# A change to a kernel

A Trainium2 kernel in raw Bass. Each change is traced through the code before it is run; then its result is given, and at the end why.

## The inputs

From the reference program:

~~~python
kernel_name = 'mk_decoder_preln_d1_seqx_r8_756cb6'
~~~

The reference program's inputs, by name, type and shape:

~~~text
x: float32 [4, 256, 256]
ctx_1024: float32 [4, 256, 128]
L0_attn_Wq: float32 [256, 2048]
L0_attn_Wk: float32 [256, 2048]
L0_attn_Wv: float32 [256, 2048]
L0_attn_Wb: float32 [256, 16]
L0_attn_bb: float32 [16]
L0_attn_Wg: float32 [256, 2048]
L0_attn_Wo: float32 [2048, 256]
L0_attn_qconv_w: float32 [2048, 4]
L0_attn_qconv_b: float32 [2048]
L0_attn_kconv_w: float32 [2048, 4]
L0_attn_kconv_b: float32 [2048]
L0_attn_qn_w: float32 [128]
L0_attn_qn_b: float32 [128]
L0_attn_kn_w: float32 [128]
L0_attn_kn_b: float32 [128]
L0_xattn_Wq: float32 [128, 128]
L0_xattn_bq: float32 [128]
L0_xattn_Wk: float32 [128, 128]
L0_xattn_bk: float32 [128]
L0_ffn_gate_weight: float32 [16, 256]
L0_ffn_e_score_correction_bias: float32 [16]
L0_ffn_gate_w: float32 [16, 128, 256]
L0_ffn_up_w: float32 [16, 128, 256]
L0_ffn_down_w: float32 [16, 256, 128]
L0_ffn_sh_gate_w: float32 [256, 256]
L0_ffn_sh_up_w: float32 [256, 256]
L0_ffn_sh_down_w: float32 [256, 256]
~~~

## The kernel

This version passes the check below. Parts that the changes do not touch are left out, as marked.

~~~python
import math
from contextlib import ExitStack
import concourse.bass as bass
from concourse import mybir
F32 = mybir.dt.float32
F32R = mybir.dt.float32r
I32 = mybir.dt.int32
ALU = mybir.AluOpType
ACT = mybir.ActivationFunctionType
AX = mybir.AxisListType
P = 128
B, L, D = 4, 256, 256
T = B * L
TT = T // P
KT = D // P
N = 512
NCH = T // N
BPC = N // L
H = 16
G = 4
# ... lines 21 to 40 left out
    n = G * g + k if isinstance(g, int) else None
    if n is not None and n < 2:
        return 2 + 8 * n
    return g * (C_HEAD * G) + (C_HEAD * k - 2)
def c_project(g, k):
    last = isinstance(g, int) and G * g + k == H - 1
    return c_values(g, k) + (0 if last else 2)
def c_scores(g, k):
    first = isinstance(g, int) and G * g + k < 2
    return c_project(g, k) + (0 if first else 2)
def c_outputs(g, k):
    return c_scores(g, k) + B
def head(g, k):
    return (g + k // G if k // G else g), k % G
def has(g, k):
# ... lines 56 to 61 stand in the diff
    def __init__(self, eng, sem, body=0):
        self.eng, self.sem, self.n, self.g, self.body = eng, sem, 0, 0, body
    def did(self, ins):
        ins.then_inc(self.sem, 1)
        self.n += 1
        return self.n
    def after(self, n):
        if self.n and n:
            self.eng.wait_ge(self.sem, self.g * self.body + n)
    def enter(self, g):
        self.g, self.start = g, self.n
    def leave(self, rounds):
        assert self.n - self.start == self.body, (self.n - self.start, self.body)
        self.g, self.n = 0, self.n + self.body * (rounds - 1)
def decoder_layer(nc, x_in, ctx_in, xw_in, xb_in, wb_in, bb_in, w_in, prm_in, wv_in, wo_in,
# ... lines 77 to 80 left out
    with ctx:
        def sb(name, cols, dt=F32, parts=P):
            return ctx.enter_context(nc.sbuf_tensor(name, [parts, cols], dt))
        def sem(name):
            return ctx.enter_context(nc.semaphore(name))
# ... lines 86 to 92 left out
        beta_tok = sb("beta_tok", TT * H)
# ... lines 94 to 129 left out
        wb = gate[:, 0:KT * H]
# ... lines 131 to 142 left out
        more, same, before, tile_start = (raw[:, i * RT:(i + 1) * RT] for i in range(4))
# ... lines 144 to 151 left out
        wb_hi, wb_lo = act_hi[:, 0:KT * H], act_lo[:, 0:KT * H]
        def two(n, c):
            return slice(n % 2 * T + c * N, n % 2 * T + (c + 1) * N)
        def e_bank(n, c, j):
            return bank[6 + j] if isinstance(n, int) and n == 2 and c == 0 else e_ring[2 * c + j]
# ... lines 157 to 168 left out
        bank = [ctx.enter_context(nc.psum_tensor(f"bank{i}", [P, N], F32)) for i in range(8)]
        a_ring, t_ring, c_ring = bank[0:2], bank[2:6], bank[6:8]
        e_ring, y_acc = bank[0:4], bank[4:8]
        p_acc = bank[2:6]
        mix_acc = bank[4:8]
        energy = (bank[0], bank[1], bank[4], bank[7])
# ... lines 175 to 197 left out
        ln_rstd, ln_norm_act, ln_norm_dve = sem("ln_rstd"), sem("ln_norm_act"), sem("ln_norm_dve")
        small_split = sem("small_split")
# ... lines 200 to 204 left out
        b_full, b_ready, b_tok_full, b_tok_ready = (
            sem("b_full"), sem("b_ready"), sem("b_tok_full"), sem("b_tok_ready"))
        b_lo_ready, r_lo_ready = sem("b_lo_ready"), sem("r_lo_ready")
# ... lines 208 to 218 left out
        def _(sp):
# ... lines 220 to 225 left out
            sp.dma_start(wb, wb_in).then_inc(ld["beta"], 16)
# ... lines 227 to 267 left out
            def step(g, k):
                n = G * g + k if isinstance(g, int) else None
                if n is None or n + 2 < H:
                    load_params(g, k + 2)
                if k % 2 == 0:
                    if n is None or n + 2 < H:
                        if n != 0:
                            sp.wait_ge(wv_lo_ready, g * 2 + k // 2)
                        load_values(g * 2 + (k // 2 + 1), (k // 2 + 1) % 2)
                    load_projection(g * 2 + k // 2)
                load_weights(g, k + 3)
                if n is None or n + 1 < H:
                    load_obet(g, k + 1)
# ... lines 281 to 333 left out
        def _(pool):
            def split_low(g, k):
# ... lines 336 to 340 left out
                nc.gpsimd.tensor_tensor(w_lo[:, w], w_raw[:, w], w_hi[:, w].bitcast(F32),
                                        ALU.subtract).then_inc(w_lo_ready, 1)
            def low_values(pair, s):
                w = slice(s * N, (s + 1) * N)
                pool.wait_ge(wv_hi_ready, pair + 1)
                nc.gpsimd.tensor_tensor(wv_lo[:, w], wv_raw[:, w], wv_hi[:, w].bitcast(F32),
                                        ALU.subtract).then_inc(wv_lo_ready, 1)
            def last_tap(g, k, some):
                for u in some:
                    pool.wait_ge(taps_done, units(g, k, 4, u + 1))
                    y = conv_of[k % 2][:, u * N:(u + 1) * N].rearrange("p (b t) -> p b t", b=BPC)[:, :, TAPS - 1:L]
                    r = tap0[:, u * N:(u + 1) * N].rearrange("p (b t) -> p b t", b=BPC)[:, :, 0:L - TAPS + 1]
                    nc.gpsimd.tensor_tensor(y, r, y, ALU.add).then_inc(conv_done, 1)
            def gated_low(g, k, c):
                cc = slice(k % G * T + c * N, k % G * T + (c + 1) * N)
                pool.wait_ge(gated_hi_ready, units(g, k, NCH, c + 1))
                nc.gpsimd.tensor_tensor(gated_lo[:, cc], gated[:, c * N:(c + 1) * N], gated_hi[:, cc].bitcast(F32),
                                        ALU.subtract).then_inc(gated_lo_ready, 1)
            def low_projection(pair, s):
                w = slice(s * 2 * D, (s + 1) * 2 * D)
# ... lines 361 to 367 stand in the diff
            low_values(0, 0)
            last_tap(0, 0, (2, 3))
            def low_shared(g, k):
                if k % 2:
                    if has(g, k):
                        low_projection(g * 2 + k // 2, k // 2 % 2)
                elif has(g, k + 2):
                    low_values(g * 2 + (k // 2 + 1), (k // 2 + 1) % 2)
            last_tap(0, 1, (0,))
            split_low(0, 2)
            def step(g, k):
                pool.wait_ge(rstd_ready, units(g, k, 1, 1))
                if has(g, k - 1):
                    gated_low(*head(g, k - 1), 0)
                if has(g, k + 1):
                    last_tap(*head(g, k + 1), (1,))
                    last_tap(*head(g, k + 1), (2,))
                low_shared(g, k)
                if has(g, k + 1):
                    last_tap(*head(g, k + 1), (3,))
                if has(g, k - 1):
                    gated_low(*head(g, k - 1), 1)
                if has(g, k + 2):
                    last_tap(*head(g, k + 2), (0,))
                if has(g, k + 1):
                    split_low(*head(g, k + 3))
# ... lines 394 to 402 left out
            def gate_up_low(n, s):
                w = slice(s * 3 * D, s * 3 * D + 2 * D)
                pool.wait_ge(w_hi_ready, n + H)
                nc.gpsimd.tensor_tensor(w_lo[:, w], w_raw[:, w], w_hi[:, w].bitcast(F32),
                                        ALU.subtract).then_inc(w_lo_ready, 1)
            def down_low(n, s):
                w = slice(s * 3 * D + 2 * D, (s + 1) * 3 * D)
                pool.wait_ge(down_hi_ready, n - 4)
                nc.gpsimd.tensor_tensor(w_lo[:, w], w_raw[:, w], w_hi[:, w].bitcast(F32),
                                        ALU.subtract).then_inc(down_lo_ready, 1)
            def early_low(n):
                hi, lo = early(n)
                s = 1 - n % 2
                pool.wait_ge(w_hi_ready, n + H)
                nc.gpsimd.tensor_tensor(lo, w_raw[:, s * 3 * D:(s + 1) * 3 * D], hi.bitcast(F32),
                                        ALU.subtract).then_inc(w_lo_ready, 1)
            def weigh(n, m, s, c):
                pool.wait_ge(u_prod, n * NCH + (c + 1 - NCH))
                if not (isinstance(n, int) and n < 5):
                    pool.wait_ge(e_hi, n * NCH + (c + 1 - 3 * NCH))
                    pool.wait_ge(e_lo, n * NCH + (c + 1 - 3 * NCH))
# ... lines 424 to 430 stand in the diff
            gate_up_low(5, 0)
            gate_up_low(6, 1)
            def step(n, m, s, up=True, down=True):
                pool.wait_ge(ld_route[s], n * 8 - (1 + s) * 8)
                weigh(n, m, s, 0)
                if up:
                    gate_up_low(n + 1, 1 - s)
                weigh(n, m, s, 1)
                if down:
                    down_low(n, s)
            step(3, 3, 0, False, False)
            step(4, 4, 1, False, False)
            step(5, 5, 0, False)
            step(6, 6, 1)
            for r in range(E_ROUTED // 2 - 3):
                for s in range(2):
                    step(r * 2 + (7 + s), 7 + s, s)
            step(E_ALL - 1, E_ALL - 1, 0)
            step(E_ALL, E_ALL, 1, False)
        @block.scalar
# ... lines 451 to 457 stand in the diff
            def half_out(i, c, dst):
                for kt in range(KT):
                    act.wait_ge(ln_full, (NCH * i + c) * KT + kt + 1)
                    nc.scalar.activation(dst[:, kt * T + c * N:kt * T + (c + 1) * N],
                                         bank[2 * c + kt][:, :], ACT.Copy).then_inc(ln_out, 1)
            def context_out(u):
                act.wait_ge(x_qk_full, u + 1)
                nc.scalar.activation(attT[:, u * N:(u + 1) * N], bank[4 + u][:, :], ACT.Identity,
                                     bias=xb[:, u // NCH:u // NCH + 1]).then_inc(x_qk_ready, 1)
            act.wait_ge(zeros_ready, 1)
            nc.scalar.activation(small[:, 0:1], dmask[:, P:P + 1], ACT.Sigmoid)
            act.wait_ge(ld["beta"], 32)
            nc.scalar.activation(wb_hi, wb, ACT.Copy).then_inc(small_split, 1)
            def high(g, k):
                s = k % 2
                w = slice(s * 3 * D, (s + 1) * 3 * D)
                act.wait_ge(ld_w[s], uses(g, k, 2) * 16)
                if not (isinstance(g, int) and G * g + k < 2):
                    act.wait_ge(a_full, units(g, k - 1, 6))
                nc.scalar.activation(w_hi[:, w], w_raw[:, w], ACT.Copy).then_inc(w_hi_ready, 1)
# ... lines 478 to 484 left out
            def first_taps(g, k, some):
                act.wait_ge(ld_prm[k % G], uses(g, k, G) * 16)
                for u in some:
                    act.wait_ge(a_full, units(g, k, 6, u + 1))
                    if not (isinstance(g, int) and G * g + k < 1):
                        act.wait_ge(conv_done, units(g, k - 1, 4, u + 1))
                    if not (isinstance(g, int) and G * g + k < 2):
                        act.wait_ge(t_full, units(g, k - 2, 8, u + 1))
                    o = (k % G) * 2 * PRM + (u // NCH) * PRM
                    nc.scalar.activation(conv_of[k % 2][:, u * N:(u + 1) * N], a_ring[u % 2][:, :], ACT.Identity,
                                         scale=prm[:, o + 3:o + 4], bias=prm[:, o + 4:o + 5])
                    nc.scalar.activation(tap0[:, u * N:(u + 1) * N], a_ring[u % 2][:, :], ACT.Copy,
                                         scale=prm[:, o:o + 1]).then_inc(a_copied, 1)
            def gates(g, k, some):
                if isinstance(g, int) and G * g + k == 1:
                    act.wait_ge(ld["obet_rows"], 16)
                for c in some:
                    act.wait_ge(a_full, units(g, k, 6, 4 + c + 1))
                    if not (isinstance(g, int) and G * g + k < G - 1):
                        act.wait_ge(c_full, c_scores(g, k - G + 1) + B)
                    nc.scalar.activation(gate[:, (k % G) * T + c * N:(k % G) * T + (c + 1) * N],
                                         a_ring[c % 2][:, :], ACT.Silu).then_inc(gate_drained, 1)
            def silu(g, k, some):
                for u in some:
                    act.wait_ge(conv_done, units(g, k, 4, u + 1))
                    c = conv_of[k % 2][:, u * N:(u + 1) * N]
                    nc.scalar.activation(c, c, ACT.Silu).then_inc(silu_done, 1)
            def normalise(g, k, some):
                act.wait_ge(rstd_ready, units(g, k, 1, 1))
                for u in some:
                    act.wait_ge(t_full, units(g, k, 8, u + 1))
                    if not (isinstance(g, int) and G * g + k < 1):
                        act.wait_ge(t_full, units(g, k - 1, 8, 4 + u + 1))
                    for i in range(G):
                        t = u * G + i
                        ins = nc.scalar.activation(tok[:, t * P:(t + 1) * P], t_ring[u][:, i * P:(i + 1) * P],
                                                   ACT.Identity, scale=rstd[:, t:t + 1], bias=nmr[:, t:t + 1])
                    ins.then_inc(t_drained, 1)
            def affine(g, k, some):
                for u in some:
                    o = (k % G) * 2 * PRM + (u // NCH) * PRM + TAPS + 1
                    n = LAST_OUT[u] if (g, k) == (NG - 1, G - 1) else u + 1
                    act.wait_ge(t_full, units(g, k, 8, 4 + n))
                    if not (isinstance(g, int) and G * g + k < 1):
                        act.wait_ge(c_full, c_scores(g, k - 1) + B)
                    nc.scalar.activation(qk[:, u * N:(u + 1) * N], t_ring[u][:, :], ACT.Identity,
                                         scale=prm[:, o:o + 1], bias=prm[:, o + 1:o + 2]).then_inc(t_drained, 1)
            def gated_high(g, k, c):
                cc = slice(k % G * T + c * N, k % G * T + (c + 1) * N)
                act.wait_ge(c_drained, c_outputs(g, k) + (c + 1))
                nc.scalar.activation(gated_hi[:, cc], gated[:, c * N:(c + 1) * N],
                                     ACT.Copy).then_inc(gated_hi_ready, 1)
            def high_projection(pair, s):
# ... lines 538 to 565 stand in the diff
                elif has(g, k + 2):
                    high_values(g, k)
            def context_exp(some):
                for t in some:
                    act.wait_ge(x_max, 2 * (t // 2) + 2)
                    nc.scalar.activation(att[:, t * L:(t + 1) * L],
                                         energy[t // 2][:, (t % 2) * L:(t % 2 + 1) * L], ACT.Exp,
                                         bias=small[:, t:t + 1],
                                         accum_out=small[:, TT + t:TT + t + 1]).then_inc(x_exp, 1)
            def context_soft(half):
                act.wait_ge(x_recip, half + 1)
                for t in range(half * G, (half + 1) * G):
                    nc.scalar.activation(att[:, t * L:(t + 1) * L], att[:, t * L:(t + 1) * L], ACT.Copy,
                                         scale=small[:, 2 * TT + t:2 * TT + t + 1]).then_inc(x_soft, 1)
            def context_att(half):
                for i, u in enumerate(att_units[2 * half:2 * half + 2], 2 * half):
# ... lines 582 to 593 stand in the diff
                normalise(g, k, (3,))
                affine(g, k, (0,))
                if has(g, k + 1):
                    gates(*head(g, k + 1), (0,))
                affine(g, k, (1,))
                if has(g, k + 1):
                    silu(*head(g, k + 1), (1,))
                    gates(*head(g, k + 1), (1,))
                affine(g, k, (2,))
                affine(g, k, (3,))
# ... lines 604 to 609 stand in the diff
                    gated_high(*head(g, k - 1), 1)
                if has(g, k + 2):
                    first_taps(*head(g, k + 2), (1,))
                if has(g, k + 1):
                    high(*head(g, k + 3))
                if has(g, k + 2):
                    silu(*head(g, k + 2), (0,))
                    first_taps(*head(g, k + 2), (2,))
                    first_taps(*head(g, k + 2), (3,))
                if has(g, k + 1):
                    gated_high(g, k, 0)
            step(0, 0)
            step(0, 1)
            for g in range(NG - 1):
                for k in (2, 3):
# ... lines 625 to 629 left out
            shared_high(g, k)
            normalise(g, k, (0, 1))
            affine(g, k, (0, 2, 1, 3))
# ... lines 633 to 672 left out
            nc.scalar.activation(rw_hi, rw, ACT.Copy).then_inc(small_split, 1)
# ... lines 674 to 692 left out
            def router_scores(c):
                act.wait_ge(r_full, c + 1)
                nc.scalar.activation(scoreT[:, c * N:(c + 1) * N], bank[4 + c][0:E_ROUTED, :],
# ... lines 696 to 699 left out
            nc.scalar.activation(score, bank[4][:, 0:TT * E_ROUTED], ACT.Copy).then_inc(r_tok_ready, 1)
# ... lines 701 to 711 left out
            def step(n, m, s, up=True):
                gate_silu(n, m)
                if up:
                    gate_up_high(n + 1, 1 - s)
                act_high(n, m)
                down_high(n, s)
# ... lines 718 to 730 left out
        def _(dve):
            steps = Steps(dve, dve_step, body=G * 15)
            def norm_factors(tiles, width, first=0):
# ... lines 734 to 736 left out
                dif = steps.did(nc.vector.tensor_tensor(s_dif[:, c], me, mo, ALU.subtract))
# ... lines 738 to 762 left out
                    out=s_t[:, c], in0=s_t[:, c], scalar=-10.0 / 3.0 * third, in1=s_t[:, c],
                    op0=ALU.add, op1=ALU.mult))
                steps.after(a)
                a = steps.did(nc.vector.scalar_tensor_tensor(
                    out=s_y[:, c], in0=s_t[:, c], scalar=15.0 / 8.0, in1=s_y[:, c],
                    op0=ALU.add, op1=ALU.mult))
                square_times(-0.5)
                a = steps.did(nc.vector.scalar_tensor_tensor(
                    out=rstd[:, c], in0=s_t[:, c], scalar=1.5, in1=s_y[:, c],
                    op0=ALU.add, op1=ALU.mult))
                steps.after(a)
                return nc.vector.scalar_tensor_tensor(
                    out=nmr[:, c], in0=s_sum[:, c], scalar=-0.5, in1=rstd[:, c],
                    op0=ALU.mult, op1=ALU.mult)
            def x_stats(t):
# ... lines 778 to 784 stand in the diff
            def half_low(i, c):
                for kt in range(KT):
                    cc = slice(kt * T + c * N, kt * T + (c + 1) * N)
                    dve.wait_ge(ln_out, (NCH * i + c) * KT + kt + 1)
                    nc.vector.tensor_tensor(xT_lo[:, cc], bank[2 * c + kt][:, :], xT_hi[:, cc].bitcast(F32),
                                            ALU.subtract).then_inc(ln_split, 1)
            nc.vector.memset(dmask[:, :], 0.0).then_inc(zeros_ready, 1)
            nc.vector.memset(obetT, 0.0).then_inc(zeros_ready, 1)
            for t in range(TT):
                dve.wait_ge(ld_x[t // G], 16)
                ins = x_stats(t)
            steps.after(steps.did(ins))
# ... lines 797 to 802 stand in the diff
            for b in range(B):
# ... lines 804 to 813 stand in the diff
                    nc.vector.tensor_reduce(small[:, t:t + 1], energy[e][:, (t % 2) * L:(t % 2 + 1) * L],
                                            op=ALU.max, axis=AX.X, negate=True).then_inc(x_max, 1)
            def context_recip(half):
                dve.wait_ge(x_exp, G * (half + 1))
                t = slice(G * half, G * (half + 1))
                nc.vector.reciprocal(small[:, 2 * TT:3 * TT][:, t], small[:, TT:2 * TT][:, t]).then_inc(x_recip, 1)
            bt_v = beta_tok[:, :].rearrange("p (t h) -> p t h", t=TT)
            def scale_values(at, h, s, units, first=0):
                for i, u in enumerate(units, first):
                    dve.wait_ge(c_full, at + (i + 1))
                    o = s * TT * PW + u * N
                    nc.vector.tensor_tensor(
                        values[:, o:o + N].rearrange("p (t h c) -> p t h c", t=2, h=2),
                        c_ring[i % 2][:, :].rearrange("p (t h c) -> p t h c", t=2, h=2),
                        bt_v[:, 2 * u:2 * u + 2, bass.ds(h, 2)].unsqueeze(3).broadcast_to([P, 2, 2, P]),
# ... lines 829 to 835 left out
            def head_stats(g, k, some):
                for u in some:
                    dve.wait_ge(t_full, units(g, k, 8, u + 1))
                    for i in range(G):
                        t = u * G + i
                        ins = nc.vector.bn_stats(stats[:, 6 * t:6 * t + 6], t_ring[u][:, i * P:(i + 1) * P])
                    if u == 2 * NCH - 1:
                        ins.then_inc(stats_ready, 1)
            def head_factors(g, k):
                if not (isinstance(g, int) and G * g + k < 1):
                    dve.wait_ge(t_drained, units(g, k - 1, 8, 4))
                dve.wait_ge(stats_ready, units(g, k, 1, 1))
                norm_factors(2 * TT, P).then_inc(rstd_ready, 1)
            def taps(g, k, u):
                o = (k % G) * 2 * PRM + (u // NCH) * PRM
                dve.wait_ge(ld_prm[k % G], uses(g, k, G) * 16)
                dve.wait_ge(a_copied, units(g, k, 4, u + 1))
                for back in (1, 2):
                    y = conv_of[k % 2][:, u * N:(u + 1) * N].rearrange("p (b t) -> p b t", b=BPC)[:, :, back:L]
                    r = a_ring[u % 2][:, :].rearrange("p (b t) -> p b t", b=BPC)[:, :, 0:L - back]
                    ins = nc.vector.scalar_tensor_tensor(
                        out=y, in0=r, scalar=prm[:, o + 3 - back:o + 4 - back], in1=y,
                        op0=ALU.mult, op1=ALU.add)
                    if back == 1:
                        steps.after(steps.did(ins))
                    else:
                        ins.then_inc(taps_done, 1)
# ... lines 863 to 865 left out
                    dve.wait_ge(c_full, c_scores(g, k) + (b + 1))
                    bb_ = slice(b * DW, (b + 1) * DW)
                    nc.vector.tensor_tensor(probs[:, bb_], c_ring[b % 2][:, 0:DW], decay[:, bb_],
                                            ALU.mult).then_inc(c_drained, 1)
            def gated_out(g, k, c):
                dve.wait_ge(gate_drained, units(g, k, NCH, NCH))
                dve.wait_ge(c_full, c_outputs(g, k) + (c + 1))
                if not (isinstance(g, int) and G * g + k < 1):
                    dve.wait_ge(gated_lo_ready, units(g, k, NCH, c - 1))
                nc.vector.tensor_tensor(gated[:, c * N:(c + 1) * N], c_ring[c % 2][:, :],
                                        gate[:, k * T + c * N:k * T + (c + 1) * N],
                                        ALU.mult).then_inc(c_drained, 1)
            def add_projection(at, i, u):
                dve.wait_ge(c_full, at + (i + 1))
                xs = x[:, u * N:(u + 1) * N]
# ... lines 881 to 886 stand in the diff
            ob = obetT.rearrange("h (b c) -> h b c", b=B)
            nc.vector.tensor_scalar(ob[:, :, 1:L], bt[:, :, 1:L], -1.0, 1.0, ALU.mult,
# ... lines 889 to 910 stand in the diff
                    taps(*head(g, k + 1), 2)
                    taps(*head(g, k + 1), 3)
                    scale_unit(g, k, 1)
                head_decay(g, k)
                if has(g, k - 2):
                    add_unit(g, k, 0)
                if has(g, k + 1):
                    head_stats(*head(g, k + 1), (0,))
                if has(g, k - 2):
                    add_unit(g, k, 1)
                if has(g, k + 1):
                    head_stats(*head(g, k + 1), (1,))
                decayed(g, k, (0,))
                decayed(g, k, (1,))
                if has(g, k + 1):
                    head_stats(*head(g, k + 1), (2,))
                decayed(g, k, (2,))
                if has(g, k + 2):
                    taps(*head(g, k + 2), 0)
                decayed(g, k, (3,))
                if has(g, k + 1):
                    head_stats(*head(g, k + 1), (3,))
                if has(g, k + 2):
                    taps(*head(g, k + 2), 1)
                gated_out(g, k, 0)
# ... lines 936 to 944 left out
            head_factors(g, k)
# ... lines 946 to 983 left out
            dve.wait_ge(small_split, 2)
            nc.vector.tensor_tensor(rw_lo, rw, rw_hi.bitcast(F32), ALU.subtract).then_inc(r_lo_ready, 1)
# ... lines 986 to 988 left out
            half_low(2, 0)
# ... lines 990 to 1002 left out
            def act_low(n, m, chunks=range(NCH)):
                for c in chunks:
                    dve.wait_ge(e_hi, n * NCH + (c + 1 - NCH))
                    nc.vector.tensor_tensor(act_lo[:, two(m, c)], weighted(m, c),
                                            act_hi[:, two(m, c)].bitcast(F32),
                                            ALU.subtract).then_inc(e_lo, 1)
            u_times(1, 1, (0,))
            half_low(2, 1)
# ... lines 1011 to 1085 left out
            act_low(6, 6)
            for r in range(E_ROUTED // 2 - 2):
                for s in range(2):
                    u_times(r * 2 + (7 + s), 7 + s)
                    act_low(r * 2 + (7 + s), 7 + s)
            for u in range(TT // 2):
                dve.wait_ge(y_full, u + 1)
                xs = x[:, u * N:(u + 1) * N]
                nc.vector.tensor_tensor(xs, y_acc[u][:, :], xs, ALU.add).then_inc(y_added, 1)
        @block.tensor
        def _(pe):
            def mm(o, l, r, start, stop):
                return nc.tensor.matmul(o, l, r, start=start, stop=stop)
            def mm3(o, l_hi, l_lo, r_hi, r_lo, start, stop, loose=False):
                nc.tensor.matmul(o, l_hi, r_lo, start=start, stop=False, skip_group_check=loose)
# ... lines 1101 to 1108 stand in the diff
                        ins = nc.tensor.transpose(bank[2 * c + kt][:, j * P:(j + 1) * P],
                                                  x_norm[:, t * D + kt * P:t * D + (kt + 1) * P], ident[:, :])
                    ins.then_inc(ln_full, 1)
            def context_qk(u):
                pe.wait_ge(ld["ctx"], 48)
                s, c = divmod(u, NCH)
                mm(bank[4 + u][:, :], xw[:, s * P:(s + 1) * P], ctxT[:, c * N:(c + 1) * N],
                   True, True).then_inc(x_qk_full, 1)
            pe.wait_ge(zeros_ready, 1)
            zeros = dmask[:, :].rearrange("p (b c) -> p b c", b=B)
# ... lines 1119 to 1125 stand in the diff
                half_transpose(0, c)
            def energies(b):
                if b < 2:
                    pe.wait_ge(gate_drained, NCH * (H - 1) + b + 1)
                elif b == 2:
                    pe.wait_ge(t_drained, 8 * (H - 1) + 2 + LAST_OUT[2])
                else:
                    pe.wait_ge(c_drained, c_outputs(NG - 1, G - 1) + 2)
                for t in (2 * b, 2 * b + 1):
                    ins = mm(energy[b][:, (t % 2) * L:(t % 2 + 1) * L], qctx[:, t * P:(t + 1) * P],
                             kctx[:, b * L:(b + 1) * L], True, True)
                ins.then_inc(x_energy, 1)
            def context_weights(c):
                pe.wait_ge(x_soft, G * (c + 1))
                for i in (2 * c, 2 * c + 1):
# ... lines 1141 to 1146 left out
                    for j in range(G):
                        t = c * G + j
                        ins = nc.tensor.transpose(bank[i % 2][:, j * P:(j + 1) * P],
                                                  att[:, t * L + nt * P:t * L + (nt + 1) * P], ident[:, :])
                    ins.then_inc(x_attT_full, 1)
            def beta_logits():
                pe.wait_ge(b_lo_ready, 1)
                for c in range(NCH):
                    for kt in range(KT):
                        w = slice(kt * H, (kt + 1) * H)
                        ins = mm3(bank[2 + c][0:H, :], wb_hi[:, w], wb_lo[:, w],
# ... lines 1158 to 1160 left out
            def beta_tokens():
                pe.wait_ge(b_ready, NCH)
                for t in range(TT):
                    ins = nc.tensor.transpose(bank[2][:, t * H:(t + 1) * H], betaT[:, t * P:(t + 1) * P],
                                              ident[0:H, 0:H])
                ins.then_inc(b_tok_full, 1)
# ... lines 1167 to 1181 left out
            def project_in(g, k, what, chunks=range(NCH)):
                s = k % 2
                if what == 0:
                    pe.wait_ge(w_lo_ready, units(g, k, 1, 1))
                for c in chunks:
                    u = what * NCH + c
                    if u >= 2:
                        pe.wait_ge(taps_done, units(g, k, 4, u - 1))
                    elif not (isinstance(g, int) and G * g + k < 1):
                        pe.wait_ge(gate_drained, units(g, k - 1, NCH, u + 1))
                    for kt in range(KT):
                        o = s * 3 * D + what * D + kt * P
                        ins = mm3(a_ring[c % 2][:, :], w_hi[:, o:o + P], w_lo[:, o:o + P],
                                  xs_(xT_hi, kt, c * N, (c + 1) * N), xs_(xT_lo, kt, c * N, (c + 1) * N),
                                  kt == 0, kt == KT - 1)
                    ins.then_inc(a_full, 1)
            def to_tokens(g, k, some):
                for u in some:
                    pe.wait_ge(silu_done, units(g, k, 4, u + 1))
                    if not (isinstance(g, int) and G * g + k < 1):
                        pe.wait_ge(t_drained, units(g, k, 8, u - 3))
                    for i in range(G):
                        t = u * G + i
                        ins = nc.tensor.transpose(t_ring[u][:, i * P:(i + 1) * P],
                                                  conv_of[k % 2][:, t * P:(t + 1) * P],
                                                  ident[:, :])
                    ins.then_inc(t_full, 1)
            def to_features(g, k, some):
                for u in some:
                    if (g, k) == (NG - 1, G - 1) and u > 1:
                        pe.wait_ge(k_normed, u - 1)
                    else:
                        pe.wait_ge(t_drained, units(g, k, 8, u + 1))
                    for i in range(G):
                        t = u * G + i
                        ins = nc.tensor.transpose(t_ring[u][:, i * P:(i + 1) * P], tok[:, t * P:(t + 1) * P],
                                                  ident[:, :])
                    ins.then_inc(t_full, 1)
# ... lines 1220 to 1266 left out
                    t = 2 * u + j
                    o = p_acc[u][:, j * D:(j + 1) * D]
                    gt, w = slice(hh * T + t * P, hh * T + (t + 1) * P), slice(hh * D, (hh + 1) * D)
                    if h == 0:
                        mm3(o, gated_hi[:, gt], gated_lo[:, gt], wo_hi[:, w], wo_lo[:, w], j == 0, False,
                            loose=True)
                    else:
                        ins = nc.tensor.matmul(o, gated[:, t * P:(t + 1) * P], wo_raw[:, D:2 * D],
                                               start=False, stop=True, skip_group_check=True)
                        if j:
                            ins.then_inc(p_full, 1)
            pe.wait_ge(ln_split, KT)
            project_in(0, 0, 0, (0,))
            pe.wait_ge(ln_split, KT * NCH)
            project_in(0, 0, 0, (1,))
# ... lines 1282 to 1298 stand in the diff
                to_features(g, k, (0,))
                if has(g, k - 2):
                    project_out(g, k, (0,))
                to_features(g, k, (1,))
                if has(g, k + 1):
                    project_in(*head(g, k + 1), 2, (0,))
                if has(g, k - 2):
                    project_out(g, k, (1,))
                to_features(g, k, (2,))
# ... lines 1308 to 1313 stand in the diff
                    project_in(*head(g, k + 2), 0, (0,))
                if has(g, k + 1):
                    to_tokens(*head(g, k + 1), (1,))
                scores(g, k, (0,))
                scores(g, k, (1,))
                if has(g, k + 1):
                    to_tokens(*head(g, k + 1), (2,))
                scores(g, k, (2,))
                if has(g, k + 2):
                    project_in(*head(g, k + 2), 0, (1,))
                scores(g, k, (3,))
                if has(g, k + 1):
                    to_tokens(*head(g, k + 1), (3,))
                outputs(g, k, (0,))
                if has(g, k + 2):
                    project_in(*head(g, k + 2), 1, (0,))
                    project_in(*head(g, k + 2), 1, (1,))
# ... lines 1331 to 1343 left out
            to_features(g, k, (0, 2))
            project_out(g, k, (1,))
            to_features(g, k, (1, 3))
# ... lines 1347 to 1383 left out
            def router_logits(c):
                pe.wait_ge(r_lo_ready, 1)
                for kt in range(KT):
                    w = slice(kt * H, (kt + 1) * H)
                    ins = mm3(bank[4 + c][0:E_ROUTED, :], rw_hi[:, w], rw_lo[:, w],
# ... lines 1389 to 1436 left out
            for t in range(TT):
                ins = nc.tensor.transpose(bank[4][:, t * E_ROUTED:(t + 1) * E_ROUTED],
# ... lines 1439 to 1469 left out
def kernel(**inputs):
# ... lines 1471 to 1481 left out
    for n in "qk":
        cw = a[f"L0_attn_{n}conv_w"].reshape(H, P, TAPS)
        cb = a[f"L0_attn_{n}conv_b"].reshape(H, P, 1)
        nw, nb = (np.broadcast_to(a[f"L0_attn_{n}n_{s}"].reshape(1, P, 1), (H, P, 1)) for s in "wb")
# ... lines 1486 to 1497 left out
    arrays = {
# ... lines 1499 to 1502 left out
        "wb": tiles(a["L0_attn_Wb"]).reshape(P, KT * H),
# ... lines 1504 to 1519 left out
~~~

## The check

Each version is built for the chip and then run in the instruction-level simulator with its race detector on. The run must end, and the outputs must be finite and agree with the reference within bounds. A version can fail by a data race, a semaphore race, a deadlock, NaN or inf, wrong values, a read of memory that it has not written, or a refusal by the build. The simulator fills memory that was never written with NaN and refuses most reads of bytes that still belong to an earlier tile.

## Change 1, to the kernel above

~~~diff
--- before.py
+++ after.py
@@ -56,6 +56,9 @@
     return not isinstance(g, int) or 0 <= G * g + k < H
 def units(g, k, per, more=0):
     return g * (G * per) + (k * per + more)
+def normed(i, c, by_dve):
+    shift = 1 if (i, c) >= (0, 1) else 0
+    return 2 * (NCH * i + c + 1) + (shift if by_dve else -shift)
 def uses(g, k, ring):
     return g * (G // ring) + (k // ring + 1)
 class Steps:
@@ -361,7 +364,7 @@
                 pool.wait_ge(wo_hi_ready, pair + 1)
                 nc.gpsimd.tensor_tensor(wo_lo[:, w], wo_raw[:, :], wo_hi[:, w].bitcast(F32),
                                         ALU.subtract).then_inc(wo_lo_ready, 1)
-            pool.wait_ge(ln_norm_dve, 2 * NCH)
+            pool.wait_ge(ln_norm_dve, normed(0, 1, True))
             split_low(0, 0)
             split_low(0, 1)
             last_tap(0, 0, (0, 1))
@@ -424,7 +427,7 @@
                 nc.gpsimd.tensor_tensor(weighted(m, c), prod[:, two(m, c)],
                                         wbc[:, s * T + c * N:s * T + (c + 1) * N],
                                         ALU.mult).then_inc(e_weighted, 1)
-            pool.wait_ge(ln_norm_dve, 2 * 3 * NCH)
+            pool.wait_ge(ln_norm_dve, normed(2, 1, True))
             early_low(3)
             early_low(4)
             pool.wait_ge(r_ready, 1)
@@ -451,7 +454,7 @@
         def _(act):
             def half_norm(i, c):
                 act.wait_ge(ln_rstd, NCH * i + c + 1)
-                for t in (G * c, G * c + 1):
+                for t in range(G * c, G * c + (1 if (i, c) == (0, 1) else 2)):
                     nc.scalar.activation(x_norm[:, t * D:(t + 1) * D], x[:, t * D:(t + 1) * D],
                                          ACT.Identity, scale=rstd[:, t:t + 1],
                                          bias=nmr[:, t:t + 1]).then_inc(ln_norm_act, 1)
@@ -538,28 +541,31 @@
                 w = slice(s * 2 * D, (s + 1) * 2 * D)
                 act.wait_ge(ld["wo"], pair * 16 + 16)
                 nc.scalar.activation(wo_hi[:, w], wo_raw[:, :], ACT.Copy).then_inc(wo_hi_ready, 1)
+            high(0, 0)
             for c in range(NCH):
                 half_norm(0, c)
-            high(0, 0)
             for c in range(NCH):
                 half_out(0, c, xT_hi)
             context_out(0)
             context_out(1)
             first_taps(0, 0, (0, 1))
-            for c in range(NCH):
+            def first_beta(c):
                 act.wait_ge(b_full, c + 1)
                 nc.scalar.activation(betaT[:, c * N:(c + 1) * N], bank[2 + c][0:H, :], ACT.Sigmoid,
                                      bias=bb).then_inc(b_ready, 1)
+            first_beta(0)
             high(0, 1)
+            first_beta(1)
+            context_out(2)
             first_taps(0, 0, (2, 3))
             act.wait_ge(ld_wv[0], 16)
             nc.scalar.activation(wv_hi[:, 0:N], wv_raw[:, 0:N], ACT.Copy).then_inc(wv_hi_ready, 1)
-            gates(0, 0, (0,))
-            context_out(2)
-            gates(0, 0, (1,))
+            silu(0, 0, (0, 1))
+            gates(0, 0, range(NCH))
             context_out(3)
+            silu(0, 0, (2, 3))
             first_taps(0, 1, (0, 1))
-            silu(0, 0, range(2 * NCH))
+            high(0, 2)
             def shared_high(g, k):
                 if k % 2:
                     high_projection(g * 2 + k // 2, k // 2)
@@ -582,12 +588,7 @@
                     act.wait_ge(x_attT_full, i + 1)
                     nc.scalar.activation(attT[:, u * N:(u + 1) * N], bank[i % 2][:, :],
                                          ACT.Copy).then_inc(x_attT_ready, 1)
-            high(0, 2)
-            silu(0, 1, (0,))
-            first_taps(0, 1, (2,))
-            first_taps(0, 1, (3,))
-            def step(g, k):
-                shared_high(g, k)
+            def whole_norm(g, k):
                 normalise(g, k, (0,))
                 normalise(g, k, (1,))
                 normalise(g, k, (2,))
@@ -604,6 +605,24 @@
                 if has(g, k + 1):
                     silu(*head(g, k + 1), (2,))
                     silu(*head(g, k + 1), (3,))
+            def step(g, k):
+                shared_high(g, k)
+                if (g, k) == (0, 0):
+                    normalise(0, 0, (0, 1, 2))
+                    first_taps(0, 1, (2,))
+                    normalise(0, 0, (3,))
+                    affine(0, 0, (0,))
+                    first_taps(0, 1, (3,))
+                    affine(0, 0, (1,))
+                    affine(0, 0, (2,))
+                    silu(0, 1, (0,))
+                    gates(0, 1, (0,))
+                    affine(0, 0, (3,))
+                    silu(0, 1, (1,))
+                    gates(0, 1, (1,))
+                    silu(0, 1, (2, 3))
+                else:
+                    whole_norm(g, k)
                 if has(g, k + 2):
                     first_taps(*head(g, k + 2), (0,))
                 if has(g, k - 1):
@@ -778,7 +797,7 @@
                 return nc.vector.bn_stats(stats[:, 6 * t:6 * t + 6], x[:, t * D:(t + 1) * D])
             def half_norm(i, c):
                 dve.wait_ge(ln_rstd, NCH * i + c + 1)
-                for t in (G * c + 2, G * c + 3):
+                for t in range(G * c + (1 if (i, c) == (0, 1) else 2), G * c + G):
                     nc.vector.tensor_scalar(x_norm[:, t * D:(t + 1) * D], x[:, t * D:(t + 1) * D],
                                             rstd[:, t:t + 1], nmr[:, t:t + 1], ALU.mult,
                                             ALU.add).then_inc(ln_norm_dve, 1)
@@ -797,6 +816,10 @@
             norm_factors(TT, D).then_inc(ln_rstd, NCH)
             for c in range(NCH):
                 half_norm(0, c)
+            for c in range(NCH):
+                half_low(0, c)
+            dve.wait_ge(small_split, 1)
+            nc.vector.tensor_tensor(wb_lo, wb, wb_hi.bitcast(F32), ALU.subtract).then_inc(b_lo_ready, 1)
             dve.wait_ge(ld["const"], 16)
             dve.wait_ge(zeros_ready, 1)
             dm = dmask[:, :].rearrange("p (b c) -> p b c", b=B)
@@ -804,10 +827,6 @@
                 nc.vector.tensor_copy(dm[:, b, 0:P], ident[:, :])
                 ins = nc.vector.tensor_copy(dm[:, b, L:L + P], ident[:, :])
             ins.then_inc(dmask_ready, 1)
-            for c in range(NCH):
-                half_low(0, c)
-            dve.wait_ge(small_split, 1)
-            nc.vector.tensor_tensor(wb_lo, wb, wb_hi.bitcast(F32), ALU.subtract).then_inc(b_lo_ready, 1)
             def context_max(e):
                 dve.wait_ge(x_energy, e + 1)
                 for t in (2 * e, 2 * e + 1):
@@ -881,6 +900,10 @@
                 nc.vector.tensor_tensor(xs, c_ring[u % 2][:, :], xs, ALU.add).then_inc(c_drained, 1)
             taps(0, 0, 0)
             taps(0, 0, 1)
+            taps(0, 0, 2)
+            taps(0, 0, 3)
+            dve.wait_ge(b_tok_full, 1)
+            nc.vector.tensor_copy(beta_tok[:, :], bank[2][:, 0:TT * H]).then_inc(b_tok_ready, 1)
             dve.wait_ge(b_ready, NCH)
             dve.wait_ge(zeros_ready, 2)
             bt = betaT.rearrange("h (b t) -> h b t", b=B)
@@ -889,22 +912,19 @@
                                     ALU.add).then_inc(obet_ready, 1)
             nc.vector.tensor_scalar(ob[:, :, L + 1:DW], bt[:, :, P + 1:L], -1.0, 1.0, ALU.mult,
                                     ALU.add).then_inc(obet_ready, 1)
-            taps(0, 0, 2)
-            taps(0, 0, 3)
-            dve.wait_ge(b_tok_full, 1)
-            nc.vector.tensor_copy(beta_tok[:, :], bank[2][:, 0:TT * H]).then_inc(b_tok_ready, 1)
-            dve.wait_ge(b_tok_ready, 1)
+            head_stats(0, 0, range(2 * NCH))
+            head_factors(0, 0)
             taps(0, 1, 0)
             taps(0, 1, 1)
+            dve.wait_ge(b_tok_ready, 1)
             scale_values(0, 0, 0, (0, 1))
-            head_stats(0, 0, range(2 * NCH))
             def scale_unit(g, k, i):
                 scale_values(c_values(g, k), g * G + (k + k % 2), (k + 1) // 2 % 2, (2 - 2 * (k % 2) + i,), i)
             def add_unit(g, k, i):
                 add_projection(c_project(g, k), i, 2 * (k % 2) + i)
             def step(g, k):
-                head_factors(g, k)
                 if has(g, k - 1):
+                    head_factors(g, k)
                     gated_out(*head(g, k - 1), 1)
                 if has(g, k + 1):
                     scale_unit(g, k, 0)
@@ -1101,8 +1121,8 @@
                 nc.tensor.matmul(o, l_lo, r_hi, start=False, stop=False, skip_group_check=loose)
                 return nc.tensor.matmul(o, l_hi, r_hi, start=False, stop=stop, skip_group_check=loose)
             def half_transpose(i, c):
-                pe.wait_ge(ln_norm_act, 2 * (NCH * i + c + 1))
-                pe.wait_ge(ln_norm_dve, 2 * (NCH * i + c + 1))
+                pe.wait_ge(ln_norm_act, normed(i, c, False))
+                pe.wait_ge(ln_norm_dve, normed(i, c, True))
                 for kt in range(KT):
                     for j in range(G):
                         t = c * G + j
@@ -1119,7 +1139,7 @@
             for i in range(WARM):
                 mm(bank[i % 2][:, 0:L].rearrange("p (b c) -> p b c", b=2), zeros[:, 0, P:L], zeros[:, 2:4, P:L],
                    True, True)
-            for u in range(2 * NCH):
+            for u in range(2 * NCH - 1):
                 context_qk(u)
             pe.wait_ge(ld["const"], 16)
             for c in range(NCH):
@@ -1282,17 +1302,29 @@
             beta_logits()
             project_in(0, 0, 1)
             beta_tokens()
+            context_qk(3)
             project_in(0, 0, 2)
-            project_in(0, 1, 0)
+            pe.wait_ge(b_tok_ready, 1)
+            to_tokens(0, 0, (0, 1))
+            project_in(0, 1, 0, (0,))
             pe.wait_ge(x_qk_ready, 2 * NCH)
+            to_tokens(0, 0, (2, 3))
+            project_in(0, 1, 0, (1,))
             values_of(0, 0, (0, 1), 1)
-            pe.wait_ge(b_tok_ready, 1)
-            to_tokens(0, 0, range(2 * NCH))
             def values_unit(g, k, i):
                 values_of(c_values(g, k), (k + 1) // 2 % 2, (2 - 2 * (k % 2) + i,), g * 2 + ((k + 1) // 2 + 1), i)
-            project_in(0, 1, 1, (0,))
-            project_in(0, 1, 1, (1,))
-            def step(g, k):
+            def first_features():
+                to_features(0, 0, (0,))
+                project_in(0, 1, 1, (0,))
+                to_features(0, 0, (1,))
+                project_in(0, 1, 1, (1,))
+                values_unit(0, 0, 0)
+                to_features(0, 0, (2,))
+                values_unit(0, 0, 1)
+                project_in(0, 1, 2, (0,))
+                to_features(0, 0, (3,))
+                project_in(0, 1, 2, (1,))
+            def features(g, k):
                 if has(g, k + 1):
                     values_unit(g, k, 0)
                     values_unit(g, k, 1)
@@ -1308,6 +1340,11 @@
                 if has(g, k + 1):
                     project_in(*head(g, k + 1), 2, (1,))
                 to_features(g, k, (3,))
+            def step(g, k):
+                if (g, k) == (0, 0):
+                    first_features()
+                else:
+                    features(g, k)
                 if has(g, k + 1):
                     to_tokens(*head(g, k + 1), (0,))
                 if has(g, k + 2):
~~~

### Trace

1. Hunks in order.
 - `normed`: new helper giving counts for `ln_norm_act` and `ln_norm_dve`.
 - Pool: both `ln_norm_dve` waits use it.
 - ACT `half_norm`: one tile for (0,1), else two.
 - ACT prologue: `high(0, 0)` moves first. `first_beta(c)` is split around `high(0, 1)`. `context_out(2)`, the silu halves of head 0 and `high(0, 2)` move.
 - ACT step (0,0): a special order of normalise, affine, first_taps, gates and silu; `whole_norm` otherwise.
 - DVE: `half_norm` takes three tiles at (0,1). `half_low` and `wb_lo` go before the `dmask` copies. `taps(0,0,2/3)`, the `beta_tok` copy and `head_stats`/`head_factors(0,0)` move up.
 - PE: `half_transpose` counts change; `context_qk(3)` (bank 7) is delayed; the `to_tokens(0,0)` halves, `project_in(0,1,*)` and `values_of` are reordered; `first_features` replaces `features` for (0,0).

2. `normed` counts. ACT increments: (0,0) 2, (0,1) 1, then 2 each, so running totals are 2, 3, 5, 7, 9, 11. `normed(i,c,False)` gives 2, 4-1=3, 6-1=5, up to 12-1=11. DVE: 2, 3, then 2 each, so 2, 5, 7, up to 13; the helper gives 2, 5, 7, 13. Tiles for (0,1): ACT has `range(4, 5)`, DVE `range(5, 8)`, covering 4 to 7 once. The Pool waits become 5 and 13, both reachable.

3. Does `high(0, 0)` going first lose an order? It waits `ld_w[0]` 16 and writes `w_hi[:, 0:768]`. It formerly followed the `ln_rstd` wait, but `half_norm` and DVE statistics touch `x`, `stats`, `rstd`, `nmr` and `x_norm`. No printed line puts `w_hi` on those bytes; the `w_hi` allocation is left out.

4. DVE start. `half_low(0,c)` waits `ln_out`, from ACT `half_out`, which waits PE `ln_full`, which waits both norms; DVE has issued all its norms. No ring forms. `wb_lo` waits `small_split` 1, which ACT raises before `high(0,0)`. The `dmask` copies still wait `const` and `zeros_ready`; the warm matmuls read columns P:L only, while the copies write 0:P and L:L+P.

5. First PE stretch. `project_in(0,0,0)` gives `a_full` 1 and 2. `beta_logits` writes banks 2 and 3 after `ln_split` 4, the end of the half_low reads. ACT runs first_taps 0,1, then `first_beta(0)`, `high(0,1)` on `ld_w[1]`, `first_beta(1)`. PE `project_in(0,0,1)` needs `taps_done` 1, 2, which DVE gives from `a_copied` 1, 2. `beta_tokens` needs `b_ready` 2. Could ACT's new wait on `ld_w[1]` before beta 1 close a ring through SP? The obet path now depends on weight load 1; SP's prologue order is left out, so that weight load's position stays unseen. No printed line makes it wait for obet.

6. DVE second stretch: `taps(0,0,2)` and 3 need `a_copied` 3, 4, from ACT first_taps (2,3) on `a_full` 3, 4, which PE issues before `beta_tokens`. The copy then needs `b_tok_full` 1. PE's `project_in(0,0,2)` needs `taps_done` 3, 4, which precede that copy on DVE. All advance.

7. Banks for the early transposes. `to_tokens(0,0,(0,1))` writes banks 2 and 3. Bank 2 was read by ACT sigmoid and by the DVE `beta_tok` copy; bank 3 by ACT. `pe.wait_ge(b_tok_ready, 1)` covers the copy, and `beta_tokens` already waited `b_ready` 2. Units 2, 3 write banks 4, 5, read by `context_out(0)` and (1); `pe.wait_ge(x_qk_ready, 2 * NCH)` precedes them. `values_of` writes banks 6 and 7 after the same wait. `context_qk(3)` in bank 7 has no earlier printed occupant.

8. Semaphores for that stretch. `silu(0,0,(0,1))` needs `conv_done` 2: Pool runs split_low(0,0), split_low(0,1) (needing `high(0,1)`, already issued) and last_tap 0, 1. Units 2, 3 come after `low_values(0,0)`, which waits `wv_hi_ready` 1; ACT issues that before silu. `gates(0,0)` needs `a_full` 5, 6, both ahead of PE's silu wait. `project_in(0,1,0,(0,))` needs `gate_drained` 1, chunk 1 needs 2. `context_out(3)` needs `x_qk_full` 4. Then silu 3, 4, PE's transposes, `a_full` 8, first_taps(0,1,1), `high(0,2)` on `a_full` 6. Closed in that order.

9. Is `gates(0,0)` safe against the later obet work? Previously obet preceded `taps(0,0,2)`, so `a_full` 5 implied it; now it does not. `wb` lies in `gate[:, 0:KT * H]`, and its last reader, `wb_lo`, raises `b_lo_ready`, which PE waits before beta logits and so before `a_full` 5. `betaT` and `obetT` placement is left out. The guard `if ... == 1: act.wait_ge(ld["obet_rows"], 16)` protects head 1's gate slot, which fits their lying outside slot 0; no printed line puts them in it.

10. DVE third stretch: `head_stats(0,0)` needs `t_full` 1..4 and leads to `head_factors`, through `stats_ready` 1. It runs before taps(0,1,0/1), while PE's path to `t_full` 4 needs only gates and silu of head 0. `rstd` is overwritten, but its half_norm readers finished long before `t_full`. In `step`, `head_factors` is now under `has(g, k - 1)`: skipped only at (0,0), so the loop's `G * 15` count stays.

11. `beta_tok`: written by the copy, read by `scale_values`; `dve.wait_ge(b_tok_ready, 1)` stands immediately before. This same-engine read after write is covered.

12. Step (0,0), PE against ACT.
 - normalise 0,1,2 give `t_drained` 1..3; to_features 0 needs 1 and gives `t_full` 5.
 - `project_in(0,1,1,(0,))` needs `taps_done` 5, gives `a_full` 9; ACT first_taps 2 follows, then normalise 3 (`t_drained` 4).
 - affine 0 takes `t_full` 5; to_features 1 and `a_full` 10 (`taps_done` 6) serve first_taps 3; affine 1 takes 6.
 - values_unit 0 and 1 give `c_full` 3, 4; to_features 2 gives `t_full` 7 for affine 2.
 - `project_in(0,1,2,(0,))` needs `taps_done` 7: DVE has scale_unit 0, then taps 2 on `a_copied` 7. It gives `a_full` 11 for gates 0.
 - to_features 3 needs `t_drained` 4 and gives 8 for affine 3; `a_full` 12 needs `taps_done` 8, from `a_copied` 8.
 No wait points forward.

13. Pool in that step: rstd 1, last_tap(0,1,1), (2), `low_values(1,1)` on `wv_hi_ready` 2 from `shared_high` at ACT step start, then last_tap 3. ACT silu(0,1,(2,3)) comes last. `obet_rows` depends on DVE work before `head_stats`, so gates(0,1) cannot be stuck on it.

14. Coverage and handover: head 1's four first_taps, four silus and two gates each run once; six projections give `a_full` 7..12. `to_tokens(0,1,(0,))` waits `t_drained` 5, the affine of unit 0. Later steps run the old order with unchanged counts.

15. Weighing: no printed wait lacks its increment, and each reused bank has its wait. The riskiest new access is `to_tokens(0,0)` into banks 2 to 5, closed by `b_tok_ready` 1 and `x_qk_ready` 4. What remains is hidden aliasing around `gate`, `attT`, `w_hi`, and SP's order. The forecast is a pass.

Verdict before the run: it passes the check (chance of passing: 82 in 100).

### Result

The version passed the check.

## Why change 1 passed

A near version deadlocked:

~~~text
DeadlockException: Deadlock detected!
simulate(): machine quiescent with 10 timeline(s) still parked — deadlock:
  Core 0: ACT waits for PL, PL waits for ACT.
  Core 0: ACT is stuck at I-913 (Activation, kernel.py:514): conv_done (Sem145) is 5 and must be >= 6. PL I-328 (TensorTensor, kernel.py:356) would add 1, but comes 3 instructions after I-324, where PL is stuck; 58 more instructions would add to it.
  Core 0: PL is stuck at I-324 (EventSemaphore, just before kernel.py:344): w_hi_ready (Sem132) is 2 and must be >= 3. ACT I-923 (Activation, kernel.py:480) would add 1, but comes 6 instructions after I-913, where ACT is stuck; 31 more instructions would add to it.
[cut]
~~~

From that version to this one:

~~~diff
--- before.py
+++ after.py
@@ -566,4 +566,5 @@
             silu(0, 0, (2, 3))
             first_taps(0, 1, (0, 1))
+            high(0, 2)
             def shared_high(g, k):
                 if k % 2:
@@ -621,5 +622,4 @@
                     gates(0, 1, (1,))
                     silu(0, 1, (2, 3))
-                    high(0, 2)
                 else:
                     whole_norm(g, k)
~~~

The change moves `high(0, 2)`, and the near version broke at that move. The deciding rule comes from the code, and the message confirms it. ACT and Pool each issue in order, so a semaphore increment that the other queue waits for must not sit behind a wait that the other queue can satisfy only after that point.

Pool issues `last_tap(0, 1, (0,))`, then `split_low(0, 2)`, then its `step(0, 0)`, which holds `last_tap(0, 1, (1,))`. After `last_tap(0, 1, (0,))`, `conv_done` is 5. `split_low(0, 2)` needs `w_hi_ready` 3, the increment of `high(0, 2)`. ACT's `silu(0, 1, (1,))` needs `conv_done` 6.

In the near version `high(0, 2)` stood after `silu(0, 1, (2, 3))`, and so after that silu as well. The message shows this ring: ACT I-913 is at `conv_done` 5 and needs 6; Pool I-324 is at `w_hi_ready` 2 and needs 3; ACT I-923 and Pool I-328 would supply them, but each sits behind the wait that the other would satisfy.

Here `high(0, 2)` follows `first_taps(0, 1, (0, 1))`, ahead of every head 1 silu. Its own printed waits are `ld_w[0]` 32 and `a_full` 6; PE issues the latter with `project_in(0, 0, 2)`. Before change 1, `high(0, 2)` also preceded `silu(0, 1, (0,))`.

The trace in hindsight. The forecast was right. Step 8 came nearest: it puts `high(0,2)` after `first_taps` "on a_full 6", which is correct, but does not say who consumes `w_hi_ready` 3. Step 13 begins Pool at "rstd 1", after `split_low(0, 2)`, so the ring that breaks the near version was not tested. One statement is false: step 10 says the path to `t_full` 4 "needs only gates and silu of head 0"; PE there also waits `b_tok_ready` 1, `w_lo_ready` 2 and `x_qk_ready` 4. The other counts hold on recount.

Steps 3, 5 and 9 rested on left-out lines (`w_hi`, SP's order, `betaT` and `obetT`). The pass settles for the simulator that these caused no failure; on the chip, not run.

To carry over. When a change reorders ACT work that feeds Pool, list Pool's whole in-order queue, including the instructions before its step function, and check that each ACT increment it waits for precedes every ACT wait on Pool's later results.
